# Differential attention layer followed by a top-2 mixture-of-experts feed-forward block

A Trainium2 kernel in raw Bass, and a series of changes to it. Each change is traced through the code, then its result is given.

Each compute engine runs one instruction stream of 64 slots per body; with `B` = 8 batches, `bodies` emits a first body, a loop of middle bodies, a last attention body and a body that only finishes the last batch. Attention is pipelined over 16 steps of four heads: TensorE fills score banks, VectorE takes row maxima, ScalarE exponentiates, VectorE combines the two maps into `xb`, and TensorE transposes and multiplies by the values. The experts of the previous batch are interleaved into slots chosen by `plan`, with GpSimd finishing the gating and adding expert outputs into `yacc`. Cross-engine order rests on hand-placed semaphores, most of which `Tally` counts within a body and `rebase` lowers at its end. Same-engine hazards on VectorE are closed by `dve_chain` through `note`, `after` and `chain`.

## The inputs

The reference program's inputs, by name, type and shape:

~~~text
L0_attn_x: float32 [8, 512, 128]
L0_attn_Wq: float32 [128, 128]
L0_attn_Wk1: float32 [128, 128]
L0_attn_Wk2: float32 [128, 128]
L0_attn_Wv: float32 [128, 128]
L0_attn_Wo: float32 [128, 128]
L0_attn_lambda_logit: float32 [16]
L0_ffn_gate_w: float32 [8, 128]
L0_ffn_w1: float32 [8, 128, 352]
L0_ffn_w2: float32 [8, 352, 128]
L0_ffn_w3: float32 [8, 128, 352]
L0_ffn_sw1: float32 [128, 192]
L0_ffn_sw2: float32 [192, 128]
L0_ffn_sw3: float32 [128, 192]
~~~

## The kernel

This version passes the check below.

~~~python
import concourse.bass as bass
from concourse import mybir
from contextlib import ExitStack
def diff_attention_moe_layer(nc, x, Wq, Wk1, Wk2, Wv, Wo, lam, gate_w, w1, w2, w3, sw1, sw2, sw3, out):
    fp32, bf16 = mybir.dt.float32, mybir.dt.bfloat16
    ALU, ACT, AX = mybir.AluOpType, mybir.ActivationFunctionType, mybir.AxisListType
    B, T, D = x.shape
    P = 128
    H = lam.shape[0]
    HD = D // H
    NJ = T // P
    G = 4
    NG = H // G
    STEPS = NJ * NG
    SLOTS = STEPS * G
    E, _, HID = w1.shape
    SH = sw1.shape[1]
    SCALE = float(HD) ** -0.5
    EPS = 1e-5
    PARTS = 3
    KR = PARTS * PARTS * HD
    RING = 3
    groups = [[P, SH - P]] + [[P, P, HID - 2 * P] for _ in range(E)]
    chunks = [(e, c, rows) for e, ch in enumerate(groups) for c, rows in enumerate(ch)]
    NC, NI, HT = len(chunks), 2 * len(chunks), T // 2
    items = [(e, c, rows, half) for e, c, rows in chunks for half in range(2)]
    NE = len(groups)
    first_item = [min(k for k in range(NI) if items[k][0] == e) for e in range(NE)]
    last_item = [max(k for k in range(NI) if items[k][0] == e) for e in range(NE)]
    T1, T2, WO, T4, LOGITS = (2, 1), (2, 2), (2, 3), (0, 0), (0, 1)
    TAIL_FILLS = (T1, T2, WO, T4, LOGITS)
    def plan(rate):
        item_at, down_at, k, credit, waiting = {}, {}, 0, 1.0, []
        for s in range(FIRST_SLOT, SLOTS):
            n, i = s // G, s % G
            credit = min(credit + rate * (BASE + n // NG + 1), 3.0)
            if waiting and waiting[0][1] + DOWN_LAG <= s and (n % NG, i) not in TAIL_FILLS:
                down_at[s] = waiting.pop(0)[0]
                continue
            item_at[s] = []
            while k < NI and credit >= 1.0 and len(item_at[s]) < 2:
                if waiting and waiting[0][0] <= items[k][0] - 2:
                    break
                item_at[s].append(k)
                credit -= 1.0
                if k in last_item:
                    waiting.append((items[k][0], s))
                k += 1
        return item_at, down_at, k == NI and not waiting
    FIRST_SLOT, DOWN_LAG, BASE, LAST_DOWN = 17, 3, 1.0, 59
    rate = 0.05
    while not plan(rate)[2] or max(plan(rate)[1]) > LAST_DOWN:
        rate += 0.005
    item_at, down_at, _ = plan(rate)
    slot_of = {k: s for s, ks in item_at.items() for k in ks}
    down_slot = {e: s for s, e in down_at.items()}
    gate_at = {s + 1: ks for s, ks in item_at.items()}
    comb_at = {s + 1: e for s, e in down_at.items()}
    assert all(slot_of[first_item[e + 2]] > down_slot[e] for e in range(NE - 2))
    FINAL_STATS, FINAL_APPLY = 61, 63
    V_SLOT = 8
    N1_SLOT, QK_SLOTS, SPLIT_SLOTS = 9, (10, 12, 14), (15, 20, 25)
    STATS_SLOT, APPLY_SLOT = 4, 7
    scratch = nc.dram_tensor("qk_parts", (3, PARTS, HD, H, T), bf16).ap()
    ctx = ExitStack()
    with ctx:
        def sb(name, shape, dt=fp32):
            return ctx.enter_context(nc.sbuf_tensor(name, shape, dt))
        def bank(name):
            return ctx.enter_context(nc.psum_tensor(name, [P, 512], fp32))
        def sem(name):
            return ctx.enter_context(nc.semaphore(name))
        GR = 6
        stacks = [sb(n, [KR, H, T], bf16) for n in ("q_stack", "k1_stack", "k2_stack")]
        ex = sb("ex", [P, 2, 2, G, T])
        xb = sb("xb", [P, G, T])
        xT = sb("xT", [P, G, T])
        vpad = sb("vpad", [P, NJ, H, 32])
        w1s, w3s = sb("w1s", [P, NC, P]), sb("w3s", [P, NC, P])
        w2s = sb("w2s", [P, NC, P])
        gact = sb("gact", [P, 2, 3, T])
        th, prod = sb("th", [P, GR, HT]), sb("prod", [P, GR, HT])
        n2T_new, n2T = sb("n2T_new", [P, T]), sb("n2T", [P, T])
        x1_new, x1 = sb("x1_new", [P, NJ, D]), sb("x1", [P, NJ, D])
        yacc, yexp = sb("yacc", [P, NJ, D]), sb("yexp", [P, 2, NJ, D])
        xin, n1T, xres = sb("xin", [P, NJ, D]), sb("n1T", [P, T]), sb("xres", [P, NJ, D])
        qf = sb("qf", [P, 3, T])
        parts = sb("parts", [P, PARTS, T], bf16)
        osb = sb("osb", [P, NG, P])
        on = sb("on", [P, H, HD])
        ao, n2, onT = (osb[:, i, :] for i in range(3))
        wT = sb("wT", [P, 5, P])
        gT = sb("gT", [P, E])
        ident = sb("ident", [P, P])
        identb, maskb = sb("identb", [P, P], bf16), sb("maskb", [P, P], bf16)
        maskf = sb("maskf", [P, P])
        nlam = sb("nlam", [P, H])
        nm = sb("nm", [P, 2, G, 2])
        Z = sb("Z", [P, 2, 2, G])
        rz, cz, nc_ = sb("rz", [P, G]), sb("cz", [P, G]), sb("negc", [P, G])
        zg, den, rden, sab = sb("zg", [P, 2, G]), sb("den", [P, H]), sb("rden", [P, H]), sb("sab", [P, 2, G])
        half = sb("half", [P, 4])
        kinds = ("in", "att", "x1", "out")
        bst = {k: sb(f"bst_{k}", [P, NJ, 6]) for k in kinds}
        mv = {k: sb(f"mv_{k}", [P, NJ, 2]) for k in kinds}
        ve = {k: sb(f"ve_{k}", [P, NJ]) for k in kinds}
        rstd = {k: sb(f"rstd_{k}", [P, NJ]) for k in kinds}
        lg, sc, se = sb("lg", [P, NJ, E]), sb("sc", [P, NJ, E]), sb("se", [P, NJ])
        m8, lmx = sb("m8", [P, NJ, 8]), sb("lmx", [P, NJ])
        gtv, eqv, cum, comb = sb("gtv", [P, NJ, E]), sb("eqv", [P, NJ, E]), sb("cum", [P, NJ, E]), sb("comb", [P, NJ, E])
        cgt, keep = sb("cgt", [P, NJ]), sb("keep", [P, NJ, E])
        fence_cell, xres_cell, pool_cell = (sb(f"{n}_cell", [P, 1]) for n in ("fence", "xres", "pool"))
        x_cell = sb("x_cell", [P, G])
        wload = xT[:, 0:2, :].rearrange("p a b -> p (a b)")
        S = [bank(f"S{i}") for i in range(RING)]
        TB, OB, HA, HB, YB = bank("TB"), bank("OB"), bank("HA"), bank("HB"), bank("YB")
        names = """
        ld_w ld_ffn ld_x ld_xres ld_lam pool_consts lam_exp
        s_full s_free nm_ready last_exps x_ready t_full t_evac
        proj_full proj_evac o_full o_evac  y_full h_full h1c_ready acc_done n2t_ready n2_ready
        st_in st_att st_x1 st_out rs_in rs_att rs_x1 rs_out n1_ready xin_free xres_free
        parts_ready parts_stored parts_free first_parts_free stack_in_use stack_free logits_ready gexp_ready
        out_ready out_stored dve_chain pool_chain pe_setup
        qf_mono p_mono y_mono g_mono""".split()
        q = {n: sem(n) for n in names}
        stack_loaded = [sem(f"stack_loaded{g}") for g in range(NG)]
        q.update({f"stack_loaded{g}": s for g, s in enumerate(stack_loaded)})
        class Tally:
            def __init__(self, eng, rings=()):
                self.eng, self.n = eng, {}
                for name, depth in rings:
                    self.n[name] = -depth
            def next(self, name, k=1):
                self.n[name] = self.n.get(name, 0) + k
                return self.n[name]
            def wait(self, name, k=1):
                v = self.next(name, k)
                if v > 0:
                    self.eng.wait_ge(q[name], v)
            def rebase(self):
                for name, v in self.n.items():
                    if v > 0:
                        self.eng.wait_ge(q[name], v)
                        self.eng.sem_inc(q[name], -v)
                    self.n[name] = min(v, 0)
        def p_base(b):
            return NI * (b - 1)
        Y_BODY = NE + 5 * NJ
        def y_base(b):
            return 0 if isinstance(b, int) and b == 0 else b * Y_BODY - (NE + 5 + 2)
        block = ctx.enter_context(nc.Block())
        def bodies(eng, f):
            f(0, True, False, True)
            with eng.Fori(1, B - 1) as b:
                f(b, True, True, True)
            f(B - 1, True, True, False)
            f(B, False, True, False)
        def fills(n):
            return [[0, 1]] if n // NG <= 1 else [[0], [1]]
        def x_buffer(m, attn):
            return xb if attn or m < STEPS - 1 else ex[:, m % 2, 0, :, :]
        H_RING = {True: 2, False: 4}
        def h_regions(k, attn):
            bank = ([HA, HB] if attn else [HA, HB, S[0], S[1]])[k % H_RING[attn]]
            return bank[:, 0:HT], bank[:, HT:T]
        def tail_block(n, i, attn, prev):
            back = 2 if n % NG == 0 else 1
            return (n // NG - back) % NJ, attn if n // NG >= back else prev
        FILLS = sum(G * len(fills(n)) for n in range(STEPS))
        assert FILLS % RING == 0
        first_fill = [sum(G * len(fills(m)) for m in range(n)) for n in range(STEPS)]
        @block.sync
        def _(sp):
            t = Tally(sp)
            def store_parts_and_stack(wait_free):
                for m in range(3):
                    t.wait("parts_ready")
                    for i in range(PARTS):
                        sp.dma_start(scratch[m, i].rearrange("d h t -> h d t"),
                                     parts[:, i, :]).then_inc(q["parts_stored"], 16)
                    t.wait("parts_stored", 16 * PARTS)
                    if wait_free or m == 2:
                        sp.sem_inc(q["parts_free"], 1)
                    else:
                        sp.sem_inc(q["first_parts_free"], 1)
                for g in range(NG):
                    if wait_free:
                        t.wait("stack_free")
                    hs = slice(G * g, G * (g + 1))
                    for i in range(PARTS):
                        r = PARTS * i * HD
                        sp.dma_start(stacks[0][r:r + PARTS * HD, hs, :],
                                     scratch[0, i, :, hs, :].unsqueeze(0).broadcast_to([PARTS, HD, G, T])
                                     ).then_inc(stack_loaded[g], 16)
                    for m in (1, 2):
                        sp.dma_start(stacks[m][:, hs, :],
                                     scratch[m, :, :, hs, :].rearrange("j d h t -> (j d) h t").unsqueeze(0)
                                     .broadcast_to([PARTS, PARTS * HD, G, T])).then_inc(stack_loaded[g], 16)
            def load_rows(dst, b):
                return sp.dma_start(dst[:, :, :], x[b].rearrange("(j p) d -> p j d", p=P)
                                    if isinstance(b, int) else
                                    x[bass.ds(b, 1)].rearrange("a (j p) d -> (a p) j d", p=P))
            load_rows(xin, 0).then_inc(q["ld_x"], 16)
            for i, w in enumerate((Wq, Wk1, Wk2, Wv, Wo)):
                sp.dma_start(wload[:, i * P:(i + 1) * P], w).then_inc(q["ld_w"], 16)
            sp.dma_start(wload[0:E, 5 * P:6 * P], gate_w).then_inc(q["ld_w"], 16)
            load_rows(xres, 0).then_inc(q["ld_xres"], 16)
            store_parts_and_stack(False)
            def load_ffn_weights():
                for src, sh, dst in ((w1, sw1, w1s), (w3, sw3, w3s)):
                    flat = dst[:, 2:, :].rearrange("p (e c) n -> p e (c n)", e=E)
                    sp.dma_start(flat[:, :, 0:HID], src.rearrange("e d h -> d e h")).then_inc(q["ld_ffn"], 16)
                    sp.dma_start(dst[:, 0:2, :].rearrange("p c n -> p (c n)")[:, 0:SH], sh).then_inc(q["ld_ffn"], 16)
                for k, (e, c, rows) in enumerate(chunks):
                    src = sw2 if e == 0 else w2[e - 1]
                    sp.dma_start(w2s[0:rows, k, :], src[c * P:c * P + rows, :]).then_inc(q["ld_ffn"], 16)
            def body(b, attn, prev, nxt):
                if nxt:
                    t.wait("xin_free")
                    load_rows(xin, b + 1).then_inc(q["ld_x"], 16)
                if not prev:
                    load_ffn_weights()
                if prev and attn:
                    t.wait("xres_free")
                    load_rows(xres, b).then_inc(q["ld_xres"], 16)
                if nxt:
                    t.wait("stack_in_use")
                    store_parts_and_stack(True)
                if prev:
                    t.wait("out_ready")
                    o = out[b - 1].rearrange("(j p) d -> p j d", p=P) if isinstance(b, int) else \
                        out[bass.ds(b - 1, 1)].rearrange("a (j p) d -> (a p) j d", p=P)
                    sp.dma_start(o, yacc[:, :, :]).then_inc(q["out_stored"], 16)
                t.rebase()
            t.rebase()
            bodies(sp, body)
        @block.gpsimd
        def _(pool):
            t = Tally(pool)
            gp = nc.gpsimd
            pool.sem_inc(q["out_stored"], 16)
            def chain(ins):
                ins.then_inc(q["pool_chain"], 1)
                t.wait("pool_chain")
            def wait_mono(name, value):
                pool.wait_ge(q[name], value)
                pool.sem_inc(q["pool_chain"], 1)
                t.wait("pool_chain")
            def inv_sqrt(kind, cols, done):
                t.wait("st_" + kind)
                chain(gp.tensor_scalar(ve[kind][:, cols], mv[kind][:, cols, 1], EPS, 0.0, ALU.add, ALU.add))
                n = cols.stop - cols.start
                gp.tensor_tensor(rstd[kind][:, cols], ve[kind][:, cols], half[:, 0:n], ALU.pow).then_inc(done, 1)
            gp.memset(half[:], -0.5)
            gp.memset(ident[:], 0.0)
            chain(gp.memset(maskf[:], 0.0))
            gp.affine_select(out=ident[:, :], in_=ident[:, :], compare_op=ALU.not_equal, fill=1.0, base=0,
                             pattern=[[-1, P]], channel_multiplier=1)
            gp.affine_select(out=maskf[:, :], in_=maskf[:, :], compare_op=ALU.is_ge, fill=-3.0e38, base=0,
                             pattern=[[-1, P]], channel_multiplier=1).then_inc(q["pool_consts"], 1)
            for dst in (w1s, w3s):
                gp.memset(dst[:, 1, SH - P:P], 0.0).then_inc(q["ld_ffn"], 1)
                gp.memset(dst[:, 4::3, HID - 2 * P:P], 0.0).then_inc(q["ld_ffn"], 1)
            inv_sqrt("in", slice(0, NJ), q["rs_in"])
            def split(b, m):
                t.wait("parts_free")
                wait_mono("qf_mono", 3 * b + (m + 1))
                chain(gp.tensor_scalar(parts[:, 0, :], qf[:, m, :], 1.0, 0.0, ALU.mult, ALU.add))
                chain(gp.tensor_tensor(qf[:, m, :], qf[:, m, :], parts[:, 0, :], ALU.subtract))
                chain(gp.tensor_scalar(parts[:, 1, :], qf[:, m, :], 1.0, 0.0, ALU.mult, ALU.add))
                gp.tensor_tensor(parts[:, 2, :], qf[:, m, :], parts[:, 1, :],
                                 ALU.subtract).then_inc(q["parts_ready"], 1)
            t.rebase()
            def body(b, attn, prev, nxt):
                y, pb = y_base(b), p_base(b)
                for s in range(SLOTS):
                    n, i = s // G, s % G
                    _, tail = tail_block(n, i, attn, prev)
                    if tail and n % NG == 2 and i == 3:
                        inv_sqrt("att", slice(0, 1), q["rs_att"])
                    if tail and n % NG == 3 and i == 2:
                        inv_sqrt("x1", slice(0, 1), q["rs_x1"])
                    for k in gate_at.get(s, ()) if prev else ():
                        e, c, _, half = items[k]
                        pool.wait_ge(q["p_mono"], pb + (k + 1))
                        chain(gp.tensor_tensor(th[:, k % GR, :], th[:, k % GR, :], prod[:, k % GR, :], ALU.mult))
                        gp.tensor_tensor(gact[:, e % 2, c, half * HT:(half + 1) * HT], th[:, k % GR, :],
                                         prod[:, k % GR, :], ALU.add).then_inc(q["g_mono"], 1)
                    if prev and s in comb_at:
                        e = comb_at[s]
                        wait_mono("y_mono", y + (y_index(attn, prev, e) + 1))
                        if e == 0:
                            t.wait("out_stored", 16)
                            gp.tensor_scalar(yacc[:, :, :], yexp[:, 0, :, :], 1.0, 0.0, ALU.mult,
                                             ALU.add).then_inc(q["acc_done"], 1)
                        else:
                            chain(gp.memset(pool_cell[:, :], 0.0))
                            gp.tensor_tensor(yacc[:, :, :], yacc[:, :, :], yexp[:, e % 2, :, :],
                                             ALU.add).then_inc(q["acc_done"], 1)
                    if nxt and s == STATS_SLOT:
                        inv_sqrt("in", slice(0, NJ), q["rs_in"])
                    if nxt and s in SPLIT_SLOTS:
                        m = SPLIT_SLOTS.index(s)
                        split(b + 1, m)
                    if prev and s == FINAL_STATS:
                        inv_sqrt("out", slice(0, NJ), q["rs_out"])
                t.rebase()
            def y_index(attn, prev, e):
                s_e = down_slot[e]
                count = e
                for s in range(s_e + 1):
                    n, i = s // G, s % G
                    count += tail_block(n, i, attn, prev)[1] and (n % NG, i) in TAIL_FILLS
                return count
            bodies(pool, body)
            pool.wait_ge(q["out_stored"], 16)
        @block.scalar
        def _(act):
            t = Tally(act)
            act.dma_start(nlam[:, :], lam.partition_broadcast(P)).then_inc(q["ld_lam"], 16)
            act.wait_ge(q["ld_lam"], 16)
            nc.scalar.activation(nlam[:, :], nlam[:, :], ACT.Exp, scale=-1.0).then_inc(q["lam_exp"], 1)
            act.wait_ge(q["pool_consts"], 1)
            nc.scalar.copy(identb[:, :], ident[:, :])
            nc.scalar.copy(maskb[:, :], maskf[:, :]).then_inc(q["pe_setup"], 1)
            def evac(dst, src):
                t.wait("t_full")
                return nc.scalar.copy(dst, src)
            evac(wT[:, 0:4, :].rearrange("p a b -> p (a b)"), TB[:, :]).then_inc(q["t_evac"], 1)
            t.wait("t_full")
            nc.scalar.copy(wT[:, 4, :], TB[:, 0:P])
            nc.scalar.copy(gT[:, :], TB[:, P:P + E]).then_inc(q["t_evac"], 1)
            def evac_proj(dst, src, done, scale=1.0):
                t.wait("proj_full")
                if scale == 1.0:
                    nc.scalar.copy(dst, src).then_inc(q[done], 1)
                else:
                    nc.scalar.mul(dst, src, scale).then_inc(q[done], 1)
            def evac_n1():
                evac_proj(n1T[:, :], HB[:, :], "proj_evac")
            def evac_qk(m):
                evac_proj(qf[:, m, :], (HA, HB)[m % 2][:, :], "qf_mono", SCALE if m == 0 else 1.0)
            evac_n1()
            for m in range(3):
                evac_qk(m)
            t.rebase()
            def exps(n, i, last):
                par, N = n % 2, P * (n // NG + 1)
                f = first_fill[n] + i * len(fills(n))
                for mats in fills(n):
                    t.wait("nm_ready")
                    for c, m in enumerate(mats):
                        ins = nc.scalar.activation(ex[:, par, m, i, 0:N], S[f % RING][:, c * N:(c + 1) * N],
                                                   ACT.Exp, bias=nm[:, par, i, m:m + 1], scale=1.0,
                                                   accum_out=Z[:, par, m, i:i + 1])
                    ins.then_inc(q["last_exps"] if last and f >= FILLS - RING else q["s_free"], 1)
                    f += 1
            def evac_x(n, i):
                N = P * (n // NG + 1)
                evac(xT[:, i, 0:N], TB[:, 0:N]).then_inc(q["t_evac"], 1)
            def body(b, attn, prev, nxt):
                gb = p_base(b)
                for s in range(SLOTS):
                    n, i = s // G, s % G
                    if attn:
                        exps(n, i, not nxt)
                    haveC = attn if n >= 2 else prev
                    if haveC:
                        evac_x((n - 2) % STEPS, i)
                    if tail_block(n, i, attn, prev)[1] and (n % NG, i) == (2, 0):
                        t.wait("o_full")
                        nc.scalar.copy(osb[:, :, :].rearrange("p a b -> p (a b)"), OB[:, :]).then_inc(q["o_evac"], 1)
                    if attn and s == V_SLOT:
                        evac_proj(vpad[:, :, :, 0:HD].rearrange("p a b c -> p (a b) c"),
                                  HA[:, :].rearrange("p (a c) -> p a c", c=HD), "proj_evac")
                    if nxt and s == N1_SLOT:
                        evac_n1()
                    if nxt and s in QK_SLOTS:
                        evac_qk(QK_SLOTS.index(s))
                    for k in item_at.get(s, ()) if prev else ():
                        if k >= GR:
                            act.wait_ge(q["g_mono"], gb + (k - GR + 1))
                        t.wait("h_full")
                        h1, _ = h_regions(k, attn)
                        nc.scalar.activation(th[:, k % GR, :], h1, ACT.Tanh, scale=0.5)
                        nc.scalar.mul(prod[:, k % GR, :], h1, 0.5).then_inc(q["h1c_ready"], 1)
                    if prev and s == NG * G + 2:
                        t.wait("logits_ready")
                        nc.scalar.activation(sc[:, :, :].rearrange("p a b -> p (a b)"),
                                             lg[:, :, :].rearrange("p a b -> p (a b)"),
                                             ACT.Exp).then_inc(q["gexp_ready"], 1)
                t.rebase()
            bodies(act, body)
        @block.vector
        def _(dve):
            t = Tally(dve)
            v = nc.vector
            def chain(ins):
                ins.then_inc(q["dve_chain"], 1)
                t.wait("dve_chain")
            def note(ins):
                ins.then_inc(q["dve_chain"], 1)
                return t.next("dve_chain")
            def after(mark):
                dve.wait_ge(q["dve_chain"], mark)
            def stats(kind, src, cols):
                for c, a in zip(cols, src):
                    m = note(v.bn_stats(bst[kind][:, c, :], a))
                after(m)
                for c in cols:
                    ins = v.bn_aggr(mv[kind][:, c, :], bst[kind][:, c, :])
                ins.then_inc(q["st_" + kind], 1)
            def normalise(dst, src, kind, c):
                return v.tensor_scalar(dst, src, mv[kind][:, c, 0:1], rstd[kind][:, c:c + 1],
                                       ALU.subtract, ALU.mult)
            v.memset(vpad[:], 0.0)
            chain(v.memset(keep[:], 1.0))
            chain(v.memset(keep[:, :, 0:1], 0.0))
            def fence():
                chain(v.memset(fence_cell[:, :], 0.0))
            def ln_in_stats():
                t.wait("ld_x", 16)
                stats("in", [xin[:, j, :] for j in range(NJ)], range(NJ))
            def ln_in_apply():
                t.wait("rs_in")
                for j in range(NJ):
                    ins = normalise(xin[:, j, :], xin[:, j, :], "in", j)
                ins.then_inc(q["n1_ready"], 1)
            ln_in_stats()
            ln_in_apply()
            for m in range(3):
                dve.wait_ge(q["qf_mono"], m + 1)
                if m:
                    dve.wait_ge(q["first_parts_free"], m)
                chain(v.tensor_copy(parts[:, 0, :], qf[:, m, :]))
                chain(v.tensor_tensor(qf[:, m, :], qf[:, m, :], parts[:, 0, :], ALU.subtract))
                chain(v.tensor_copy(parts[:, 1, :], qf[:, m, :]))
                v.tensor_tensor(parts[:, 2, :], qf[:, m, :], parts[:, 1, :],
                                ALU.subtract).then_inc(q["parts_ready"], 1)
            dve.wait_ge(q["lam_exp"], 1)
            chain(v.tensor_scalar(nlam[:, :], nlam[:, :], 1.0, None, ALU.add))
            chain(v.reciprocal(nlam[:, :], nlam[:, :]))
            chain(v.tensor_scalar(nlam[:, :], nlam[:, :], -1.0, None, ALU.mult))
            t.rebase()
            def row_max(n, i):
                par, N = n % 2, P * (n // NG + 1)
                f = first_fill[n] + i * len(fills(n))
                for mats in fills(n):
                    t.wait("s_full")
                    v.tensor_reduce(nm[:, par, i, mats[0]:mats[-1] + 1],
                                    S[f % RING][:, 0:len(mats) * N].rearrange("p (m n) -> p m n", n=N),
                                    AX.X, ALU.max, negate=True).then_inc(q["nm_ready"], 1)
                    f += 1
            def coefs(m):
                par, g = m % 2, m % NG
                note(v.reciprocal(rz[:, :], Z[:, par, 1, :]))
                note(v.tensor_tensor(cz[:, :], nlam[:, G * g:G * g + G], Z[:, par, 0, :], ALU.mult))
                mark = note(v.tensor_scalar(zg[:, par, :], Z[:, par, 0, :], 1e-6, None, ALU.mult))
                after(mark)
                mark = note(v.tensor_tensor(nc_[:, :], cz[:, :], rz[:, :], ALU.mult))
                after(mark)
            def abs_sum(m, h, src):
                after(t.n["dve_chain"])
                note(v.tensor_reduce(sab[:, m % 2, h:h + 1], src[:, h, 0:P * (m // NG + 1)], AX.X, ALU.add,
                                     apply_absolute_value=True))
            def denominators(m):
                g = m % NG
                after(t.n["dve_chain"])
                note(v.tensor_tensor(den[:, G * g:G * g + G], sab[:, m % 2, :], zg[:, m % 2, :], ALU.max))
            def combine(m, h, dst):
                par, N = m % 2, P * (m // NG + 1)
                v.scalar_tensor_tensor(out=dst[:, h, 0:N], in0=ex[:, par, 1, h, 0:N],
                                       scalar=nc_[:, h:h + 1], in1=ex[:, par, 0, h, 0:N],
                                       op0=ALU.mult, op1=ALU.add).then_inc(q["x_ready"], 1)
            def tail_slot(n, i, jt):
                if n % NG == 2 and i == 0:
                    after(t.n["dve_chain"])
                    note(v.reciprocal(rden[:, :], den[:, :]))
                if (n % NG, i) == T1:
                    after(t.n["dve_chain"])
                    t.wait("y_full")
                    v.tensor_tensor(on[:, :, :], YB[:, :].rearrange("p (h d) -> p h d", d=32)[:, :, 0:HD],
                                    rden[:, :].unsqueeze(2).broadcast_to([P, H, HD]),
                                    ALU.mult).then_inc(q["y_mono"], 1)
                if (n % NG, i) == T2:
                    t.wait("y_full")
                    v.tensor_copy(onT[:, :], YB[:, 0:P]).then_inc(q["y_mono"], 1)
                if (n % NG, i) == WO:
                    t.wait("y_full")
                    v.tensor_copy(ao[:, :], YB[:, 0:D]).then_inc(q["y_mono"], 1)
                    fence()
                    stats("att", [ao[:, :]], [0])
                if n % NG == 3 and i == 1:
                    t.wait("rs_att")
                    chain(normalise(ao[:, :], ao[:, :], "att", 0))
                    if jt == 0:
                        t.wait("ld_xres", 16)
                    chain(v.tensor_tensor(x1_new[:, jt, :], ao[:, :], xres[:, jt, :], ALU.add))
                    stats("x1", [x1_new[:, jt, :]], [0])
                if n % NG == 3 and i == 3:
                    t.wait("rs_x1")
                    normalise(n2[:, :], x1_new[:, jt, :], "x1", 0).then_inc(q["n2_ready"], 1)
                    if jt == NJ - 1:
                        v.memset(xres_cell[:, :], 0.0).then_inc(q["xres_free"], 1)
                if (n % NG, i) == T4:
                    t.wait("y_full")
                    v.tensor_copy(n2T_new[:, jt * P:(jt + 1) * P], YB[:, 0:P]).then_inc(q["y_mono"], 1)
                    if jt == NJ - 1:
                        fence()
                        v.tensor_copy(n2T[:, :], n2T_new[:, :]).then_inc(q["n2t_ready"], 1)
                        v.tensor_copy(x1[:, :, :], x1_new[:, :, :])
            def read_logits(jt):
                t.wait("y_full")
                v.tensor_copy(lg[:, jt, :], YB[:, 0:E]).then_inc(q["y_mono"], 1)
            def router_exp():
                fence()
                chain(v.tensor_reduce(lmx[:, :], lg[:, :, :], AX.X, ALU.max))
                v.tensor_tensor(lg[:, :, :], lg[:, :, :], lmx[:, :].unsqueeze(2).broadcast_to([P, NJ, E]),
                                ALU.subtract).then_inc(q["logits_ready"], 1)
            def router_top2():
                t.wait("gexp_ready")
                chain(v.tensor_reduce(se[:, :], sc[:, :, :], AX.X, ALU.add))
                chain(v.reciprocal(se[:, :], se[:, :]))
                chain(v.tensor_tensor(sc[:, :, :], sc[:, :, :], se[:, :].unsqueeze(2).broadcast_to([P, NJ, E]), ALU.mult))
                for j in range(NJ):
                    m = note(v.max(m8[:, j, :], sc[:, j, :]))
                after(m)
                second = m8[:, :, 1:2].broadcast_to([P, NJ, E])
                v.tensor_tensor(gtv[:, :, :], sc[:, :, :], second, ALU.is_gt)
                v.tensor_tensor(cgt[:, :], m8[:, :, 0], m8[:, :, 1], ALU.is_gt)
                m = note(v.tensor_tensor(eqv[:, :, :], sc[:, :, :], second, ALU.is_equal))
                after(m)
                m = note(v.tensor_copy(comb[:, :, :], eqv[:, :, :]))
                after(m)
                chain(v.tensor_tensor(comb[:, :, 0], eqv[:, :, 0], cgt[:, :], ALU.add))
                flat = "p a b -> p (a b)"
                chain(v.tensor_tensor_scan(cum[:, :, :].rearrange(flat), keep[:, :, :].rearrange(flat),
                                           comb[:, :, :].rearrange(flat), 0.0, ALU.mult, ALU.add))
                chain(v.scalar_tensor_tensor(out=eqv[:, :, :].rearrange(flat), in0=cum[:, :, :].rearrange(flat),
                                             scalar=2.0, in1=eqv[:, :, :].rearrange(flat),
                                             op0=ALU.is_le, op1=ALU.mult))
                chain(v.tensor_tensor(gtv[:, :, :], gtv[:, :, :], eqv[:, :, :], ALU.add))
                chain(v.tensor_tensor(comb[:, :, :], gtv[:, :, :], sc[:, :, :], ALU.mult))
            def body(b, attn, prev, nxt):
                for s in range(SLOTS):
                    n, i = s // G, s % G
                    jt, tail = tail_block(n, i, attn, prev)
                    haveB, haveC = attn if n >= 1 else prev, attn if n >= 2 else prev
                    if attn:
                        row_max(n, i)
                    for k in gate_at.get(s, ()) if prev else ():
                        t.wait("h1c_ready")
                        v.tensor_tensor(prod[:, k % GR, :], prod[:, k % GR, :], h_regions(k, attn)[1],
                                        ALU.mult).then_inc(q["p_mono"], 1)
                    m, h, have = (n - 1, 0, haveB) if i == 3 else (n - 2, i + 1, haveC)
                    if have:
                        abs_sum(m % STEPS, h, x_buffer(m % STEPS, attn))
                    if haveB and i == 2:
                        if not attn:
                            t.wait("last_exps", RING)
                        coefs((n - 1) % STEPS)
                    m, h, have = (n - 1, i - 2, haveB) if i >= 2 else (n - 2, i + 2, haveC)
                    if have:
                        combine(m % STEPS, h, x_buffer(m % STEPS, attn))
                        note(v.memset(x_cell[:, h % G:h % G + 1], 0.0))
                    if haveC and i == 3:
                        denominators((n - 2) % STEPS)
                    if prev and s in comb_at:
                        e = comb_at[s]
                        t.wait("y_full")
                        if e >= 2:
                            dve.wait_ge(q["acc_done"], e - 1)
                        dst = yexp[:, e % 2, :, :]
                        src = YB[:, :].rearrange("p (j d) -> p j d", j=NJ)
                        if e == 0:
                            v.tensor_copy(dst, src).then_inc(q["y_mono"], 1)
                        else:
                            v.tensor_tensor(dst, src, comb[:, :, e - 1:e].broadcast_to([P, NJ, D]),
                                            ALU.mult).then_inc(q["y_mono"], 1)
                    if tail:
                        tail_slot(n, i, jt)
                        if (n % NG, i) == LOGITS:
                            read_logits(jt)
                    if prev and s == NG * G + 2:
                        router_exp()
                    if prev and s == NG * G + 4:
                        router_top2()
                    if nxt and s == STATS_SLOT:
                        ln_in_stats()
                    if nxt and s == APPLY_SLOT:
                        ln_in_apply()
                    if prev and s == FINAL_STATS:
                        dve.wait_ge(q["acc_done"], NE)
                        t.next("acc_done", NE)
                        stats("out", [yacc[:, j, :] for j in range(NJ)], range(NJ))
                    if prev and s == FINAL_APPLY:
                        t.wait("rs_out")
                        for j in range(NJ):
                            m = note(normalise(yacc[:, j, :], yacc[:, j, :], "out", j))
                        after(m)
                        v.tensor_tensor(yacc[:, :, :], yacc[:, :, :], x1[:, :, :],
                                        ALU.add).then_inc(q["out_ready"], 1)
                t.rebase()
            bodies(dve, body)
        @block.tensor
        def _(pe):
            t = Tally(pe, [("t_evac", 1), ("s_free", RING)])
            mm, tr = nc.tensor.matmul, nc.tensor.transpose
            def t_fill_wait():
                t.wait("t_evac")
            def t_fill_keep():
                pe.wait_ge(q["t_evac"], t.n["t_evac"] + 1)
            pe.wait_ge(q["ld_w"], 6 * 16)
            pe.wait_ge(q["pe_setup"], 1)
            t_fill_wait()
            for i in range(4):
                last = tr(TB[:, i * P:(i + 1) * P], wload[:, i * P:(i + 1) * P], ident[:, :])
            last.then_inc(q["t_full"], 1)
            t_fill_wait()
            tr(TB[:, 0:P], wload[:, 4 * P:5 * P], ident[:, :])
            tr(TB[:, P:P + E], wload[0:E, 5 * P:6 * P], ident[0:E, 0:E]).then_inc(q["t_full"], 1)
            def n1_transposes():
                t.wait("n1_ready")
                for j in range(NJ):
                    last = tr(HB[:, j * P:(j + 1) * P], xin[:, j, :], ident[:, :])
                last.then_inc(q["proj_full"], 1)
            def project(m, b):
                bank, half_t = (HA, HB)[m % 2], T // 2
                if m == 2:
                    pe.wait_ge(q["qf_mono"], 3 * b + 1)
                first = mm(bank[:, 0:half_t], wT[:, m, :], n1T[:, 0:half_t], start=True, stop=True)
                if m == 0:
                    first.then_inc(q["xin_free"], 1)
                mm(bank[:, half_t:T], wT[:, m, :], n1T[:, half_t:T], start=True, stop=True).then_inc(q["proj_full"], 1)
            n1_transposes()
            t.wait("proj_evac")
            t_fill_keep()
            for m in range(3):
                project(m, 0)
            t.rebase()
            def scores(n, i, signal=None):
                j, h = n // NG, G * (n % NG) + i
                N = P * (j + 1)
                f = first_fill[n] + i * len(fills(n))
                for mats in fills(n):
                    t.wait("s_free")
                    for c, m in enumerate(mats):
                        first = mm(S[f % RING][:, c * N:(c + 1) * N], stacks[0][:, h, j * P:(j + 1) * P],
                                   stacks[1 + m][:, h, 0:N], start=True, stop=False)
                        if signal:
                            first.then_inc(q[signal], 1)
                            signal = None
                        last = mm(S[f % RING][:, (c + 1) * N - P:(c + 1) * N], identb[:, :], maskb[:, :],
                                  start=False, stop=True)
                    last.then_inc(q["s_full"], 1)
                    f += 1
            def transposes(m, h, src, signal=None):
                t.wait("x_ready")
                t_fill_wait()
                for c in range(m // NG + 1):
                    last = tr(TB[:, c * P:(c + 1) * P], src[:, h, c * P:(c + 1) * P], ident[:, :])
                    if signal and c == 0:
                        last.then_inc(q[signal], 1)
                last.then_inc(q["t_full"], 1)
            def values(n):
                j, g = n // NG, n % NG
                t_fill_keep()
                for c in range(j + 1):
                    for i in range(G):
                        last = mm(OB[32 * i:32 * i + 32, g * P:(g + 1) * P], vpad[:, c, G * g + i, :],
                                  xT[:, i, c * P:(c + 1) * P], start=(c == 0), stop=(c == j))
                if g == NG - 1:
                    last.then_inc(q["o_full"], 1)
            def body(b, attn, prev, nxt):
                pb, yb = p_base(b), y_base(b)
                yn = 0
                def y_wait():
                    nonlocal yn
                    first = isinstance(b, int) and b == 0 and yn == 0
                    if not first:
                        pe.wait_ge(q["y_mono"], yb + yn)
                    yn += 1
                for s in range(SLOTS):
                    n, i = s // G, s % G
                    jt, tail = tail_block(n, i, attn, prev)
                    haveC = attn if n >= 2 else prev
                    haveD = attn if n >= 3 else prev
                    if attn:
                        if n < NG and i == 0:
                            t.wait(f"stack_loaded{n}", 16 * (PARTS + 2))
                        scores(n, i, "stack_in_use" if nxt and n == NG - 1 and i == 0 else None)
                    if tail and (n % NG, i) == T1:
                        y_wait()
                        t.wait("o_evac")
                        for g in range(NG):
                            last = tr(YB[:, g * P:(g + 1) * P], osb[:, g, :], ident[:, :])
                        last.then_inc(q["y_full"], 1)
                    if tail and (n % NG, i) == T2:
                        y_wait()
                        tr(YB[:, 0:P], on[:, :, :].rearrange("p h d -> p (h d)"), ident[:, :]).then_inc(q["y_full"], 1)
                    if tail and (n % NG, i) == WO:
                        y_wait()
                        mm(YB[:, 0:D], onT[:, :], wT[:, 4, :], start=True, stop=True).then_inc(q["y_full"], 1)
                    if tail and (n % NG, i) == T4:
                        y_wait()
                        t.wait("n2_ready")
                        tr(YB[:, 0:P], n2[:, :], ident[:, :]).then_inc(q["y_full"], 1)
                    if tail and (n % NG, i) == LOGITS:
                        y_wait()
                        mm(YB[:, 0:E], n2T_new[:, jt * P:(jt + 1) * P], gT[:, :], start=True,
                           stop=True).then_inc(q["y_full"], 1)
                    if haveD and i == 0:
                        values((n - 3) % STEPS)
                    if haveC:
                        m = (n - 2) % STEPS
                        transposes(m, i, x_buffer(m, attn), "stack_free" if nxt and n >= STEPS - NG and i == 3 else None)
                    if attn and s == V_SLOT:
                        for j in range(NJ):
                            last = mm(HA[:, j * P:(j + 1) * P], n1T[:, j * P:(j + 1) * P], wT[:, 3, :],
                                      start=True, stop=True)
                        last.then_inc(q["proj_full"], 1)
                    if nxt and s == N1_SLOT:
                        n1_transposes()
                    if attn and s == QK_SLOTS[0]:
                        t.wait("proj_evac", 2 if nxt else 1)
                    if nxt and s in QK_SLOTS:
                        project(QK_SLOTS.index(s), b + 1)
                    if prev and s in down_at:
                        e = down_at[s]
                        y_wait()
                        pe.wait_ge(q["g_mono"], pb + (last_item[e] + 1))
                        for j in range(NJ):
                            for c, rows in enumerate(groups[e]):
                                last = mm(YB[:, j * P:(j + 1) * P], gact[0:rows, e % 2, c, j * P:(j + 1) * P],
                                          w2s[0:rows, first_item[e] // 2 + c, :],
                                          start=(c == 0), stop=(c == len(groups[e]) - 1))
                        last.then_inc(q["y_full"], 1)
                    for k in item_at.get(s, ()) if prev else ():
                        if k == 0:
                            t.wait("n2t_ready")
                            if nxt:
                                pe.wait_ge(q["qf_mono"], 3 * (b + 1) + 3)
                        if k >= H_RING[attn]:
                            pe.wait_ge(q["p_mono"], pb + (k + 1 - H_RING[attn]))
                        h1, h3 = h_regions(k, attn)
                        half = items[k][3]
                        n2_half = n2T[:, half * HT:(half + 1) * HT]
                        mm(h1, w1s[:, k // 2, :], n2_half, start=True, stop=True)
                        mm(h3, w3s[:, k // 2, :], n2_half, start=True, stop=True).then_inc(q["h_full"], 1)
                if attn and not prev:
                    pe.wait_ge(q["ld_ffn"], 16 * (4 + NC) + 4)
                t.rebase()
            bodies(pe, body)
_INS = ['L0_attn_x', 'L0_attn_Wq', 'L0_attn_Wk1', 'L0_attn_Wk2', 'L0_attn_Wv', 'L0_attn_Wo', 'L0_attn_lambda_logit',
        'L0_ffn_gate_w', 'L0_ffn_w1', 'L0_ffn_w2', 'L0_ffn_w3', 'L0_ffn_sw1', 'L0_ffn_sw2', 'L0_ffn_sw3']
_OUT = ((8, 512, 128), 'float32')
def kernel(**inputs):
    import numpy as _np
    import concourse.bacc as _bacc
    from concourse import mybir as _mybir
    from concourse.bass_utils import run_bass_kernel_spmd as _run
    nc = _bacc.Bacc("TRN2", target_bir_lowering=False, num_devices=1)
    arrays, args = {}, []
    for name in _INS:
        a = _np.ascontiguousarray(inputs[name])
        arrays[name] = a
        args.append(nc.dram_tensor(name, a.shape, _mybir.dt.from_np(a.dtype), kind="ExternalInput").ap())
    out = nc.dram_tensor("out", _OUT[0], _mybir.dt.from_np(_np.dtype(_OUT[1])), kind="ExternalOutput").ap()
    diff_attention_moe_layer(nc, *args, out)
    r = _run(nc, [arrays], core_ids=[0])
    return r.results[0]["out"]
~~~

## The check

Each version is built for the chip and then run in the instruction-level simulator with its race detector on. The run must end, and the outputs must be finite and agree with the reference within bounds. A version can fail by a data race (a PSUM bank conflict among them), a semaphore race, a deadlock, NaN or inf, wrong values, a read of memory that it has not written, or a refusal by the build. The simulator fills memory that was never written with NaN and refuses most reads of bytes that still belong to an earlier tile.

## Change 1, to the kernel above

~~~diff
--- before.py
+++ after.py
@@ -116,7 +116,7 @@
         TB, OB, HA, HB, YB = bank("TB"), bank("OB"), bank("HA"), bank("HB"), bank("YB")
         names = """
         ld_w ld_ffn ld_x ld_xres ld_lam pool_consts lam_exp
-        s_full s_free nm_ready last_exps x_ready t_full t_evac
+        s_full s_free nm_ready last_exps x_ready t_full t_evac abs_ready
         proj_full proj_evac o_full o_evac  y_full h_full h1c_ready acc_done n2t_ready n2_ready
         st_in st_att st_x1 st_out rs_in rs_att rs_x1 rs_out n1_ready xin_free xres_free
         parts_ready parts_stored parts_free first_parts_free stack_in_use stack_free logits_ready gexp_ready
@@ -366,7 +366,12 @@
                         exps(n, i, not nxt)
                     haveC = attn if n >= 2 else prev
                     if haveC:
-                        evac_x((n - 2) % STEPS, i)
+                        m = (n - 2) % STEPS
+                        evac_x(m, i)
+                        if i == G - 1:
+                            x = x_buffer(m, attn)[:, i, 0:P * (m // NG + 1)]
+                            nc.scalar.activation(x, x, ACT.Abs,
+                                                 accum_out=sab[:, m % 2, i:i + 1]).then_inc(q["abs_ready"], 1)
                     if tail_block(n, i, attn, prev)[1] and (n % NG, i) == (2, 0):
                         t.wait("o_full")
                         nc.scalar.copy(osb[:, :, :].rearrange("p a b -> p (a b)"), OB[:, :]).then_inc(q["o_evac"], 1)
@@ -465,6 +470,7 @@
                                      apply_absolute_value=True))
             def denominators(m):
                 g = m % NG
+                t.wait("abs_ready")
                 after(t.n["dve_chain"])
                 note(v.tensor_tensor(den[:, G * g:G * g + G], sab[:, m % 2, :], zg[:, m % 2, :], ALU.max))
             def combine(m, h, dst):
@@ -545,7 +551,7 @@
                 for s in range(SLOTS):
                     n, i = s // G, s % G
                     jt, tail = tail_block(n, i, attn, prev)
-                    haveB, haveC = attn if n >= 1 else prev, attn if n >= 2 else prev
+                    haveB, haveC, haveD = (attn if n >= back else prev for back in (1, 2, 3))
                     if attn:
                         row_max(n, i)
                     for k in gate_at.get(s, ()) if prev else ():
@@ -553,7 +559,7 @@
                         v.tensor_tensor(prod[:, k % GR, :], prod[:, k % GR, :], h_regions(k, attn)[1],
                                         ALU.mult).then_inc(q["p_mono"], 1)
                     m, h, have = (n - 1, 0, haveB) if i == 3 else (n - 2, i + 1, haveC)
-                    if have:
+                    if have and h < G - 1:
                         abs_sum(m % STEPS, h, x_buffer(m % STEPS, attn))
                     if haveB and i == 2:
                         if not attn:
@@ -563,8 +569,8 @@
                     if have:
                         combine(m % STEPS, h, x_buffer(m % STEPS, attn))
                         note(v.memset(x_cell[:, h % G:h % G + 1], 0.0))
-                    if haveC and i == 3:
-                        denominators((n - 2) % STEPS)
+                    if haveD and i == 0:
+                        denominators((n - 3) % STEPS)
                     if prev and s in comb_at:
                         e = comb_at[s]
                         t.wait("y_full")
~~~

The absolute row sum of head `G - 1` moves from `abs_sum` on the Vector engine to an in-place `ACT.Abs` with `accum_out` on ScalarE, and `denominators` runs one slot later behind `abs_ready`. Two things are to be checked: whether the in-place write to `x_buffer` falls between the transposes' read and the next `combine`, and whether `den` is complete before `tail_slot` takes its reciprocal.

For step `m`, `combine` writes head 3 at step `m+2`, `i == 1`, and raises `x_ready`. TensorE waits for that in `transposes`, whose last transpose raises `t_full`. ScalarE waits for `t_full` in `evac_x(m, i)`, and `nc.scalar.activation(x, x, ACT.Abs,` is queued behind it, so the signed values have been read. The next writer of the head is `combine(m+1, 3)` at step `m+3`, `i == 1`; the Vector queue passes `t.wait("abs_ready")` at `i == 0` of that step. Increments are 14 in the first body, 16 in each middle one and 2 in the last; waits are 13, 16 and 3. Both total 16·`B`.

The last group of block `j` is step `4j+3`, so its `denominators` runs at step `4j+6`, `i == 0`, the slot of `v.reciprocal(rden[:, :], den[:, :])`. It is printed ahead of `tail_slot`, is counted by `note`, and `after(t.n["dve_chain"])` precedes the reciprocal. `zg` is rewritten by `coefs` two slots later, behind the `after` in head 2's `abs_sum` at `i == 1`. Every reuse is ordered.

Verdict: it passes the check.

Result: the version passed the check.

## Change 2, on top of change 1

~~~diff
--- before.py
+++ after.py
@@ -368,7 +368,7 @@
                     if haveC:
                         m = (n - 2) % STEPS
                         evac_x(m, i)
-                        if i == G - 1:
+                        if i >= G - 2:
                             x = x_buffer(m, attn)[:, i, 0:P * (m // NG + 1)]
                             nc.scalar.activation(x, x, ACT.Abs,
                                                  accum_out=sab[:, m % 2, i:i + 1]).then_inc(q["abs_ready"], 1)
@@ -559,12 +559,14 @@
                         v.tensor_tensor(prod[:, k % GR, :], prod[:, k % GR, :], h_regions(k, attn)[1],
                                         ALU.mult).then_inc(q["p_mono"], 1)
                     m, h, have = (n - 1, 0, haveB) if i == 3 else (n - 2, i + 1, haveC)
-                    if have and h < G - 1:
+                    if have and h < G - 2:
                         abs_sum(m % STEPS, h, x_buffer(m % STEPS, attn))
                     if haveB and i == 2:
                         if not attn:
                             t.wait("last_exps", RING)
                         coefs((n - 1) % STEPS)
+                    if haveD and i == 0:
+                        t.wait("abs_ready")
                     m, h, have = (n - 1, i - 2, haveB) if i >= 2 else (n - 2, i + 2, haveC)
                     if have:
                         combine(m % STEPS, h, x_buffer(m % STEPS, attn))
~~~

ScalarE now computes the absolute row sums of heads `G - 2` and `G - 1`, and the Vector engine takes one additional `abs_ready` wait at `i == 0`. Two things are to be checked: whether the in-place `ACT.Abs` on head 2 of `x_buffer` finishes before `combine` rewrites that head, and whether the two `abs_ready` waits per step match ScalarE's increments so `denominators` reads finished `sab` columns.

ScalarE's Abs on head 2 of step `m` follows `evac_x(m, 2)` at step `m+2`. Head 2 is rewritten by `combine(m+1, 2)` at step `m+3`, `i == 0`, and the new `t.wait("abs_ready")` stands ahead of it. Each step raises `abs_ready` twice, head 2 first; the new wait takes the first count and the one in `denominators` the second. Both places hold.

What breaks is `zg`, which has two halves indexed by `m % 2`. In the first body `denominators(0)` reads `zg[:, 0, :]` at step 3, `i == 0`, counted by `note`. `coefs(2)` writes that half at step 3, `i == 2`. With `h < G - 2`, `abs_sum` no longer runs at `i == 1` or `i == 2`, and its `after(t.n["dve_chain"])` goes with it. In `coefs`, `after(mark)` comes only after the `zg` write, so no wait covers the read: a write-after-read race.

Six Vector instructions on a strict FIFO separate the two, so a chip would most likely keep its values; the detector's rule is what is broken.

Verdict: it fails with a data race.

Result: the version failed with a data race.

~~~text
RaceCondition: Single-core race (core 0)
WRITE(zg) without proper synchronization with prior op READ(zg) which is DVE instruction #82, but this WRITE is only synchronized with DVE instructions through #81.
Prior Instruction I-3580 : DVE TensorTensor wait:S[dve_chain]>=23 out=[dt.float32@den_set:[[16, 128], [1, 4]]] in=[dt.float32@sab_set:[[8, 128], [1, 4]], dt.float32@zg_set:[[8, 128], [1, 4]]] op=AluOpType.max  update:S[dve_chain]++1
Current Instruction I-3589 : DVE TensorScalarPtr out=[dt.float32@zg_set:[[8, 128], [1, 4]]] in=[dt.float32@Z_set:[[16, 128], [1, 4]], 0.000001] op0=AluOpType.mult reverse0=False op1=AluOpType.bypass reverse1=False apply_transpose=False is_tensor_scalar_addr=False is_scalar_tensor_tensor=False is_tensor_tensor_scan=False negate_second_output=False  update:S[dve_chain]++1
~~~

## Change 3, on top of change 1

~~~diff
--- before.py
+++ after.py
@@ -236,7 +236,7 @@
             bodies(sp, body)
         @block.gpsimd
         def _(pool):
-            t = Tally(pool)
+            t = Tally(pool, [("parts_free", 1)])
             gp = nc.gpsimd
             pool.sem_inc(q["out_stored"], 16)
             def chain(ins):
@@ -258,9 +258,18 @@
                              pattern=[[-1, P]], channel_multiplier=1)
             gp.affine_select(out=maskf[:, :], in_=maskf[:, :], compare_op=ALU.is_ge, fill=-3.0e38, base=0,
                              pattern=[[-1, P]], channel_multiplier=1).then_inc(q["pool_consts"], 1)
-            for dst in (w1s, w3s):
-                gp.memset(dst[:, 1, SH - P:P], 0.0).then_inc(q["ld_ffn"], 1)
-                gp.memset(dst[:, 4::3, HID - 2 * P:P], 0.0).then_inc(q["ld_ffn"], 1)
+            gp.memset(w1s[:], 0.0)
+            chain(gp.memset(w3s[:], 0.0))
+            for src, sh, dst in ((w1, sw1, w1s), (w3, sw3, w3s)):
+                flat = dst[:, 2:, :].rearrange("p (e c) n -> p e (c n)", e=E)
+                pool.dma_start(flat[:, :, 0:HID], src.rearrange("e d h -> d e h")).then_inc(q["ld_ffn"], 16)
+                pool.dma_start(dst[:, 0:2, :].rearrange("p c n -> p (c n)")[:, 0:SH], sh).then_inc(q["ld_ffn"], 16)
+            w2e = w2s[:, 2:, :].rearrange("p (e c) n -> p e c n", e=E)
+            for e, ch in enumerate(groups):
+                src = sw2 if e == 0 else w2[e - 1]
+                for c, rows in enumerate(ch):
+                    dst = w2s[0:rows, c, :] if e == 0 else w2e[0:rows, e - 1, c, :]
+                    pool.dma_start(dst, src[c * P:c * P + rows, :]).then_inc(q["ld_ffn"], 16)
             inv_sqrt("in", slice(0, NJ), q["rs_in"])
             def split(b, m):
                 t.wait("parts_free")
~~~

GpSimd now clears `w1s` and `w3s` whole and issues FFN weight DMAs counted on `ld_ffn`, and its Tally starts `parts_free` with a depth of 1. Two things are to be checked: whether each `split` still waits until the preceding stores have finished reading `parts`, and whether TensorE's `ld_ffn` wait implies every weight write, including those of `load_ffn_weights`, is ordered and landed.

A depth of 1 starts `parts_free` at -1, so in the first body the three `split` calls wait for nothing, 1 and 2. The prologue's `store_parts_and_stack(False)` already raises `parts_free` once, at `m == 2`. The second `split` therefore passes on that old count and may overwrite `parts` while SP's store of the first is still reading it. This is a fault, at slot 20.

An earlier one lies in the weights. GpSimd's prologue issues 4 + `NC` DMAs into `w1s`, `w3s` and `w2s`. SP still runs `if not prev:` / `load_ffn_weights()` in its first body, writing the same bytes with another 4 + `NC`. SP never waits on `ld_ffn`, so its first copy into `w1s` is unordered against GpSimd's. The Trainium skill's DMA page says only a completion semaphore orders such transfers. TensorE's threshold `16 * (4 + NC) + 4`, against twice `16 * (4 + NC)` increments, proves neither set landed.

SP issues these loads before its first-body store of `parts`, so the race on `w1s` is met first.

Verdict: it fails with a data race.

Result: the version failed with a data race.

~~~text
RaceCondition: Single-core race (core 0)
WRITE(w1s) without proper synchronization with prior op WRITE(w1s) that updates ld_ffn to 16, but this WRITE only waited on ld_ffn >= 0. Both are SDMA packets (numbered per (queue, engine) ring, over the whole run, in the order their producers registered them): prior is packets on SWDGE queue 0 (qPoolDynamic) engines 0,1,2,3,4,5,6,7,8,9,10,11,12,13,14,15 (#0 on engine 0); current is packets on HWDGE queue of SP (qSPDynamicHW) engines 0,1,2,3,4,5,6,7,8,9,10,11,12,13,14,15 (#38 on engine 0): different DMA queues, and nothing but a waited semaphore orders packets across queues. Remedy: wait the e [cut]
[cut]
~~~

## Change 4, to the kernel above

~~~diff
--- before.py
+++ after.py
@@ -57,7 +57,7 @@
     gate_at = {s + 1: ks for s, ks in item_at.items()}
     comb_at = {s + 1: e for s, e in down_at.items()}
     assert all(slot_of[first_item[e + 2]] > down_slot[e] for e in range(NE - 2))
-    FINAL_STATS, FINAL_APPLY = 61, 63
+    FINAL_STATS, FINAL_APPLY = 60, 62
     V_SLOT = 8
     N1_SLOT, QK_SLOTS, SPLIT_SLOTS = 9, (10, 12, 14), (15, 20, 25)
     STATS_SLOT, APPLY_SLOT = 4, 7
~~~

The final layer norm's statistics and its application to `yacc` each move one slot earlier, to slots 60 and 62. Two things are to be checked: whether the last expert's slot in `comb_at` lets GpSimd bring `acc_done` to `NE` while the Vector engine waits in slot 60, and whether GpSimd can reach `inv_sqrt("out")` and signal `rs_out` without needing Vector work placed after the slot 62 wait.

`plan` puts a down projection only where `(n % NG, i) not in TAIL_FILLS`, and the `while` loop keeps the largest such slot at or below `LAST_DOWN` = 59. Slots 57, 58 and 59 are (2, 1), (2, 2) and (2, 3), which are `T1`, `T2` and `WO`, so the last projection is in slot 56 or earlier and its `comb_at` entry in 57 or earlier. GpSimd's final `acc_done` increment needs the `y_mono` that the Vector engine raises in that same slot, before it blocks in slot 60. The wait for `NE` is met.

On GpSimd the only wait on another engine between slot 57 and `inv_sqrt("out"` in slot 60 is for `st_att` in slot 59, raised by the Vector engine's `WO` code in slot 59. `st_out` comes from `stats("out"` in slot 60. `rs_out` therefore rests on Vector work through slot 60, and the wait is in slot 62. `inv_sqrt("x1"` stands later on GpSimd, and its `st_x1` is raised in slot 61. `x1` was copied in slot 16 and `yacc` has all `NE` terms.

Verdict: it passes the check.

Result: the version passed the check.
